# A change to a kernel

A Trainium2 kernel in Tile for eight cores. Each change is traced through the code before it is run; then its result is given, and at the end why.

## The inputs

From the reference program:

~~~python
kernel_name = 'mk_flamingo_gated_d1_seqx_r4_4e4fe0'
~~~

The reference program's inputs, by name, type and shape, before any split over the cores:

~~~text
x: bfloat16 [2, 1024, 256]
ctx_768: bfloat16 [2, 64, 192]
g_xattn: bfloat16 [1]
g_ffn: bfloat16 [1]
L0_xattn_g_x: bfloat16 [256]
L0_xattn_b_x: bfloat16 [256]
L0_xattn_g_c: bfloat16 [192]
L0_xattn_b_c: bfloat16 [192]
L0_xattn_Wq: bfloat16 [256, 1024]
L0_xattn_Wk: bfloat16 [192, 1024]
L0_xattn_Wv: bfloat16 [192, 1024]
L0_xattn_Wo: bfloat16 [1024, 256]
L0_ffn_router_w: bfloat16 [256, 8]
L0_ffn_router_b: bfloat16 [8]
L0_ffn_w1: bfloat16 [8, 256, 512]
L0_ffn_b1: bfloat16 [8, 512]
L0_ffn_w2: bfloat16 [8, 512, 256]
L0_ffn_b2: bfloat16 [8, 256]
L0_ffn_sw1: bfloat16 [2, 256, 512]
L0_ffn_sb1: bfloat16 [2, 512]
L0_ffn_sw2: bfloat16 [2, 512, 256]
L0_ffn_sb2: bfloat16 [2, 256]
~~~

## The kernel

This version passes the check below.

~~~python
import contextlib
import concourse.tile as tile
import concourse.bass as bass
from concourse import mybir
from concourse.libnrt import PhysicalAddress, get_dma_mask_from_physical, logical_to_physical_core_id
BF = mybir.dt.bfloat16
F32 = mybir.dt.float32
A = mybir.AluOpType
AF = mybir.ActivationFunctionType
AX = mybir.AxisListType
EPS = 1e-5
def input_shard_spec():
    return {
        "x": ("core_a", ("core_b", "hbm"), None),
        "ctx_768": ("core_a", None, None),
    }
def kernel(tc, ins, outs):
    nc = tc.nc
    out = outs[0]
    x_d, ctx_d = ins["x"], ins["ctx_768"]
    I = lambda n: ins["L0_xattn_" + n]
    Fi = lambda n: ins["L0_ffn_" + n]
    mm = nc.tensor.matmul
    V, S, G, T = nc.vector, nc.scalar, nc.gpsimd, nc.tensor
    SY = nc.sync
    with tc.sbuf_pool(name="sb", bufs=1) as sb:
        x_sb = sb.tile([128, 2, 256], BF, name="x_sb")
        SY.dma_start(out=x_sb[:], in_=x_d[0].rearrange("(p t) d -> p t d", t=2))
        c_sb = sb.tile([64, 192], BF, name="c_sb")
        S.dma_start(out=c_sb[:], in_=ctx_d[0])
        vx = sb.tile([128, 2, 2], F32, name="vx")
        vc = sb.tile([96, 2, 2], F32, name="vc")
        vcb = sb.tile([96, 2, 2], BF, name="vcb")
        for i in range(2):
            G.dma_start(out=vx[:, i, :], in_=I(("g_x", "b_x")[i])[:].rearrange("(p j) -> p j", j=2))
        wq = sb.tile([128, 2, 1024], BF, name="wq")
        SY.dma_start(out=wq[:], in_=I("Wq").rearrange("(p j) m -> p j m", j=2))
        for i in range(2):
            SY.dma_start(out=vcb[:, i, :], in_=I(("g_c", "b_c")[i])[:].rearrange("(p j) -> p j", j=2))
        wk = sb.tile([96, 2, 1024], BF, name="wk")
        SY.dma_start(out=wk[:], in_=I("Wk").rearrange("(p j) m -> p j m", j=2))
        tgr = sb.tile([128, 2], BF, name="tgr")
        SY.dma_start(out=tgr[:, 0:1], in_=ins["g_xattn"][:].unsqueeze(0).broadcast_to([128, 1]))
        SY.dma_start(out=tgr[:, 1:2], in_=ins["g_ffn"][:].unsqueeze(0).broadcast_to([128, 1]))
        wv = sb.tile([96, 2, 1024], BF, name="wv")
        SY.dma_start(out=wv[:], in_=I("Wv").rearrange("(p j) m -> p j m", j=2))
        wo = sb.tile([128, 8, 256], BF, name="wo")
        for hf in range(2):
            SY.dma_start(out=wo[64 * hf:64 * hf + 64],
                         in_=I("Wo")[512 * hf:512 * hf + 512].rearrange("(q p) d -> p q d", p=64))
        warm = sb.tile([128, 512], BF, name="warm")
        V.memset(warm[:], 0.0)
        epst = sb.tile([128, 2], F32, name="epst")
        V.memset(epst[:, 0:1], EPS * EPS)
        V.memset(epst[:, 1:2], EPS)
        idb = sb.tile([128, 128], BF, name="idb")
        V.memset(idb[:], 1.0)
        G.affine_select(out=idb[:], in_=idb[:], pattern=[[-1, 128]], compare_op=A.is_equal,
                        fill=0.0, base=0, channel_multiplier=1)
        mhalf = sb.tile([128, 2], F32, name="mhalf")
        G.memset(mhalf[:], -0.5)
        iota = sb.tile([128, 8], F32, name="iota")
        G.iota(iota[:], pattern=[[1, 8]], base=0, channel_multiplier=0, allow_small_or_imprecise_dtypes=True)
        blk = sb.tile([128, 128], BF, name="blk")
        V.memset(blk[:], 0.0)
        V.memset(blk[0:64, 0:64], 1.0)
        V.memset(blk[64:128, 64:128], 1.0)
        vB = sb.tile([128, 8, 128], BF, name="vB")
        V.memset(vB[:], 0.0)
        cT = sb.tile([10, 256], BF, name="cT")
        G.memset(cT[:], 1.0)
        every = sb.tile([128, 2, 7, 256], BF, name="every")
        V.memset(every[:, 0], 0.0)
        negm = sb.tile([128, 2, 2, 64], BF, name="negm")
        V.memset(negm[:], 0.0)
        sel0 = sb.tile([128, 8], BF, name="sel0")
        sel = sb.tile([128, 4, 2, 64], BF, name="sel")
        G.tensor_tensor(out=sel0[:], in0=idb[:, 0:8], in1=idb[:, 64:72], op=A.add)
        G.tensor_copy(out=sel[:], in_=sel0[:].rearrange("p (a b) -> p b a", a=2).unsqueeze(3).broadcast_to([128, 4, 2, 64]))
        G.memset(every[:, 1], 0.0)
        S.preload_act_table_set("natural_log_exp_and_others")
        rbb = sb.tile([128, 8], BF, name="rbb")
        SY.dma_start(out=rbb[:], in_=Fi("router_b")[:].unsqueeze(0).broadcast_to([128, 8]))
        rw = sb.tile([128, 2, 8], BF, name="rw")
        SY.dma_start(out=rw[:], in_=Fi("router_w").rearrange("(p j) e -> p j e", j=2))
        b1r = sb.tile([10, 512], BF, name="b1r")
        SY.dma_start(out=b1r[0:2, :], in_=Fi("sb1")[:])
        SY.dma_start(out=b1r[2:10, :], in_=Fi("b1")[:])
        w1s = sb.tile([128, 2, 2, 512], BF, name="w1s")
        SY.dma_start(out=w1s[:], in_=Fi("sw1").rearrange("e (p j) h -> p e j h", j=2))
        b2r = sb.tile([10, 256], BF, name="b2r")
        SY.dma_start(out=b2r[0:8, :], in_=Fi("b2")[:])
        SY.dma_start(out=b2r[8:10, :], in_=Fi("sb2")[:])
        w2s = sb.tile([128, 2, 4, 256], BF, name="w2s")
        SY.dma_start(out=w2s[:], in_=Fi("sw2").rearrange("e (k p) d -> p e k d", p=128))
        w1t, w2t = [], []
        for g in range(4):
            a = sb.tile([128, 2, 2, 512], BF, name=f"w1_{g}")
            b = sb.tile([128, 2, 4, 256], BF, name=f"w2_{g}")
            SY.dma_start(out=a[:], in_=Fi("w1")[2 * g:2 * g + 2].rearrange("e (p j) h -> p e j h", j=2))
            SY.dma_start(out=b[:], in_=Fi("w2")[2 * g:2 * g + 2].rearrange("e (k p) d -> p e k d", p=128))
            w1t.append(a)
            w2t.append(b)
        W1 = lambda e: w1s[:, e] if e < 2 else w1t[(e - 2) // 2][:, e % 2]
        W2 = lambda e: w2s[:, e] if e < 2 else w2t[(e - 2) // 2][:, e % 2]
        def stats(src, dst, nm):
            np_ = src.shape[0]
            st = sb.tile([np_, 6], F32, name=nm + "st")
            V.bn_stats(out=st[:], in_=src)
            V.bn_aggr(out=dst, in_=st[:])
        E = mybir.EngineType
        with tc.psum_pool(name="psA", bufs=1) as ps, contextlib.ExitStack() as order:
            def bank(nm, shape=(128, 512), dt=F32, tag="b", bufs=4):
                return ps.tile(list(shape), dt, name=nm, tag=tag, bufs=bufs)
            def small(nm, shape, dt):
                return ps.tile(list(shape), dt, name=nm, tag="tr", bufs=3)
            idle = bank("idle", tag="f", bufs=1)
            def fill(n, cols=128):
                for _ in range(n):
                    mm(idle[:, 0:cols], lhsT=warm[:, 0:128], rhs=warm[:, 0:cols], start=True, stop=True)
            def rstd(mv, scale, eps):
                ln = sb.tile(list(mv.shape), F32, name="ln")
                S.activation(out=ln[:], in_=mv, func=AF.Ln, scale=scale, bias=eps)
                S.activation(out=mv, in_=ln[:], func=AF.Exp, scale=-0.5)
            order.enter_context(tc.manual_schedule(engines={E.PE, E.DVE, E.Activation}))
            fill(8, 512)
            mvx = sb.tile([128, 2, 2], F32, name="mvx")
            mvc = sb.tile([64, 2], F32, name="mvc")
            xn = sb.tile([128, 2, 256], BF, name="xn")
            xnT = sb.tile([128, 2, 256], BF, name="xnT")
            cn = sb.tile([64, 192], BF, name="cn")
            cnT = sb.tile([96, 2, 64], BF, name="cnT")
            stx = sb.tile([128, 2, 6], F32, name="stx")
            def norm_x(t):
                V.tensor_scalar(out=xn[:, t, :], in0=x_sb[:, t, :], scalar1=mvx[:, t, 0:1], scalar2=mvx[:, t, 1:2],
                                op0=A.subtract, op1=A.mult)
            def turn_x(t):
                px = [small("px", [128, 128], BF) for j in range(2)]
                for j in range(2):
                    T.transpose(out=px[j][:], in_=xn[:, t, j::2], identity=idb[:])
                V.tensor_scalar(out=xnT[:, 0, t * 128:(t + 1) * 128], in0=px[0][:],
                                scalar1=vx[:, 0, 0:1], scalar2=vx[:, 1, 0:1], op0=A.mult, op1=A.add)
                S.activation(out=xnT[:, 1, t * 128:(t + 1) * 128], in_=px[1][:], func=AF.Identity,
                             bias=vx[:, 1, 1:2], scale=vx[:, 0, 1:2])
            G.tensor_copy(out=vc[:], in_=vcb[:])
            V.bn_stats(out=stx[:, 0, :], in_=x_sb[:, 0, :])
            V.bn_aggr(out=mvx[:, 0, :], in_=stx[:, 0, :])
            rstd(mvx[:, 0, 1:2], 1.0 + EPS, epst[:, 0:1])
            stats(c_sb[:], mvc[:], "c")
            rstd(mvc[:, 1:2], 1.0, epst[0:64, 1:2])
            V.bn_stats(out=stx[:, 1, :], in_=x_sb[:, 1, :])
            norm_x(0)
            V.bn_aggr(out=mvx[:, 1, :], in_=stx[:, 1, :])
            V.tensor_scalar(out=cn[:], in0=c_sb[:], scalar1=mvc[:, 0:1], scalar2=mvc[:, 1:2],
                            op0=A.subtract, op1=A.mult)
            turn_x(0)
            rstd(mvx[:, 1, 1:2], 1.0 + EPS, epst[:, 0:1])
            qT = sb.tile([128, 8, 256], BF, name="qT")
            kT = sb.tile([128, 8, 64], BF, name="kT")
            def queries(t, half, evac):
                pq = bank("pq", (128, 4, 128))
                for i in range(4):
                    m = half * 4 + i
                    for j in range(2):
                        mm(pq[:, i, :], lhsT=wq[:, j, m * 128:(m + 1) * 128], rhs=xnT[:, j, t * 128:(t + 1) * 128],
                           start=(j == 0), stop=(j == 1))
                for i in range(0, 4, 4 // len(evac)):
                    n = 4 // len(evac)
                    m = half * 4 + i
                    evac[i // n](out=qT[:, m:m + n, t * 128:(t + 1) * 128], in_=pq[:, i:i + n, :])
            def keys():
                pk = bank("pk", (128, 8, 64))
                for m in range(8):
                    for j in range(2):
                        mm(pk[:, m, :], lhsT=wk[:, j, m * 128:(m + 1) * 128], rhs=cnT[:, j, :],
                           start=(j == 0), stop=(j == 1))
                S.copy(out=kT[:], in_=pk[:])
            def values(hh, evac):
                pv = small("pv", [128, 512], F32)
                r = slice(64 * hh, 64 * hh + 64)
                for j in range(2):
                    mm(pv[r, :], lhsT=cnT[:, j, :], rhs=wv[:, j, hh * 512:(hh + 1) * 512], start=(j == 0),
                       stop=(j == 1), tile_position=(0, 64 * hh))
                return lambda: evac(out=vB[r, :, r], in_=pv[r, :].rearrange("p (a b) -> p a b", b=64))
            pc = small("pc", [96, 2, 64], BF)
            for j in range(2):
                T.transpose(out=pc[:, j, :], in_=cn[:, j::2], identity=idb[0:64, 0:64])
            for j in range(2):
                V.tensor_scalar(out=cnT[:, j, :], in0=pc[:, j, :], scalar1=vc[:, 0, j:j + 1],
                                scalar2=vc[:, 1, j:j + 1], op0=A.mult, op1=A.add)
            queries(0, 0, [S.copy])
            norm_x(1)
            queries(0, 1, [V.tensor_copy])
            keys()
            turn_x(1)
            nmT = sb.tile([128, 2, 128], BF, name="nmT")
            aT = sb.tile([128, 2, 2, 4, 128], BF, name="aT")
            oT = sb.tile([128, 2, 4, 256], BF, name="oT")
            oS = sb.tile([128, 2, 4, 2, 64], BF, name="oS")
            psm, pT, pd, po, ls, sS = {}, {}, {}, {}, {}, {}
            def scores(t, parities):
                for s in parities:
                    psm[t, s] = bank("psm", (128, 8, 64))
                for p in range(8):
                    for s in parities:
                        r = slice(64 * s, 64 * s + 64)
                        mm(psm[t, s][:, p, :], lhsT=qT[r, p, t * 128:(t + 1) * 128], rhs=kT[r, p, :],
                           start=True, stop=True, tile_position=(64 * s, 0))
            def row_max(t, s):
                V.tensor_reduce(out=negm[:, t, s, 0:8], in_=psm[t, s][:], axis=AX.X, op=A.max, negate=True)
            def turn_max(t, s, evac):
                pn = small("pn", [64, 128], BF)
                T.transpose(out=pn[:], in_=negm[:, t, s], identity=idb[:])
                evac(out=nmT[64 * s:64 * s + 64, t, :], in_=pn[:])
            def scores_T(t, s):
                pT[t, s] = bank("pT", (128, 4, 128))
                r = slice(64 * s, 64 * s + 64)
                for m in range(4):
                    for hf in range(2):
                        mm(pT[t, s][64 * hf:64 * hf + 64, m, :], lhsT=kT[r, hf * 4 + m, :],
                           rhs=qT[r, hf * 4 + m, t * 128:(t + 1) * 128], start=(m == 0), stop=False,
                           tile_position=(64 * s, 64 * hf), skip_group_check=True)
            def probs(t, s):
                for m in range(4):
                    mm(pT[t, s][:, m, :], lhsT=sel[64 * s:64 * s + 64, m].rearrange("p a b -> p (a b)"),
                       rhs=nmT[64 * s:64 * s + 64, t, :], start=False, stop=(m == 3), tile_position=(64 * s, 0),
                       skip_group_check=True)
            def exps(t, s):
                S.activation(out=aT[:, t, s], in_=pT[t, s][:], func=AF.Exp, scale=0.125)
            def sums(t, s):
                pd[t, s] = small("pd", [128, 4, 128], F32)
                mm(pd[t, s][:], lhsT=blk[:], rhs=aT[:, t, s], start=True, stop=True)
            def weigh(t, s):
                po[t, s] = bank("po", (128, 4, 128))
                for m in range(4):
                    mm(po[t, s][:, m, :], lhsT=vB[:, 2 * m + s, :], rhs=aT[:, t, s, m, :], start=True, stop=True)
            def weigh_rows(t):
                pd[t] = small("pd", [128, 2, 4, 2], F32)
                for s in range(2):
                    for m in range(4):
                        mm(pd[t][:, s, m, :], lhsT=aT[:, t, s, m, :], rhs=blk[:, ::64], start=True, stop=True)
                for s in range(2):
                    po[t, s] = small("po", [128, 4, 2, 64], F32)
                    for m in range(4):
                        mm(po[t, s][:, m], lhsT=aT[:, t, s, m, :], rhs=vB[:, 2 * m + s, :], start=True, stop=True)
                recs = sb.tile([128, 2, 4, 2], F32, name="recs")
                V.reciprocal(out=recs[:], in_=pd[t][:])
                for s in range(2):
                    V.tensor_tensor(out=oS[:, s], in0=po[t, s][:], in1=recs[:, s].unsqueeze(3).broadcast_to([128, 4, 2, 64]),
                                    op=A.mult)
            def turn_rows(t, s, evac):
                pt = small("pt", [128, 4, 128], BF)
                for m in range(4):
                    T.transpose(out=pt[:, m, :], in_=oS[:, s, m].rearrange("p a b -> p (a b)"), identity=idb[:])
                evac(out=oT[:, s, :, t * 128:(t + 1) * 128], in_=pt[:])
            def log_sums(t, s):
                ls[t, s] = sb.tile([128, 4, 128], F32, name=f"ls{t}{s}")
                S.activation(out=ls[t, s][:], in_=pd[t, s][:], func=AF.Ln)
            def take_sums(t, s):
                sS[t, s] = sb.tile([128, 4, 128], F32, name=f"sS{t}{s}")
                S.activation(out=sS[t, s][:], in_=ls[t, s][:], func=AF.Exp, scale=-1.0)
            def normalize(t, s):
                V.tensor_tensor(out=oT[:, s, :, t * 128:(t + 1) * 128], in0=po[t, s][:], in1=sS[t, s][:], op=A.mult)
            x2 = sb.tile([128, 2, 256], F32, name="x2")
            xfT = sb.tile([128, 2, 256], BF, name="xfT")
            mvf = sb.tile([128, 2, 2], F32, name="mvf")
            pw = {}
            def project(t, s):
                if s == 0:
                    pw[t] = bank("pw", (128, 256), tag="f", bufs=1) if t == 0 else small("pw", [128, 256], F32)
                for m in range(4):
                    mm(pw[t][:], lhsT=oT[:, s, m, t * 128:(t + 1) * 128], rhs=wo[:, 2 * m + s, :],
                       start=(s == 0 and m == 0), stop=(s == 1 and m == 3))
            def residual(t):
                V.scalar_tensor_tensor(out=x2[:, t, :], in0=pw[t][:], scalar=tg[:, 0:1], in1=x_sb[:, t, :],
                                       op0=A.mult, op1=A.add)
            def moments(t):
                stats(x2[:, t, :], mvf[:, t, :], f"f{t}")
                V.tensor_scalar(out=mvf[:, t, 1:2], in0=mvf[:, t, 1:2], scalar1=EPS, scalar2=None, op0=A.add)
                G.tensor_tensor(out=mvf[:, t, 1:2], in0=mvf[:, t, 1:2], in1=mhalf[:, 0:1], op=A.pow)
            xfs = {}
            def norm(t):
                xfs[t] = sb.tile([128, 256], BF, name=f"xf{t}")
                V.tensor_scalar(out=xfs[t][:], in0=x2[:, t, :], scalar1=mvf[:, t, 0:1], scalar2=mvf[:, t, 1:2],
                                op0=A.subtract, op1=A.mult)
            def turn_norm(t, evac):
                pf = small("pf", [128, 2, 128], BF)
                for j in range(2):
                    T.transpose(out=pf[:, j, :], in_=xfs[t][:, j::2], identity=idb[:])
                evac(out=xfT[:, :, t * 128:(t + 1) * 128], in_=pf[:])
            tg = sb.tile([128, 2], F32, name="tg")
            htg2 = sb.tile([128, 1], F32, name="htg2")
            gdum = sb.tile([128, 1], F32, name="gdum")
            b1T = sb.tile([128, 4, 10], F32, name="b1T")
            def tanh_gates():
                V.tensor_scalar(out=tg[:], in0=tg[:], scalar1=1.0, scalar2=None, op0=A.add)
                V.reciprocal(out=tg[:], in_=tg[:])
                V.tensor_scalar(out=tg[:], in0=tg[:], scalar1=-2.0, scalar2=1.0, op0=A.mult, op1=A.add)
                V.tensor_scalar(out=htg2[:], in0=tg[:, 1:2], scalar1=0.5, scalar2=None, op0=A.mult)
            scores(0, (0, 1))
            row_max(0, 0)
            row_max(0, 1)
            values(0, S.copy)()
            scores_T(0, 0)
            turn_max(0, 0, S.copy)
            take_v = values(1, V.tensor_copy)
            turn_max(0, 1, V.tensor_copy)
            V.tensor_scalar(out=tg[:], in0=tgr[:], scalar1=40.0, scalar2=None, op0=A.min)
            S.activation(out=tg[:], in_=tg[:], func=AF.Exp, scale=2.0)
            take_v()
            probs(0, 0)
            exps(0, 0)
            scores_T(0, 1)
            probs(0, 1)
            exps(0, 1)
            tanh_gates()
            sums(0, 0)
            log_sums(0, 0)
            fill(3)
            sums(0, 1)
            log_sums(0, 1)
            take_sums(0, 0)
            queries(1, 0, [V.tensor_copy])
            weigh(0, 0)
            take_sums(0, 1)
            normalize(0, 0)
            weigh(0, 1)
            queries(1, 1, [S.copy])
            pbt = small("pbt", [128, 4, 10], BF)
            for k in range(4):
                T.transpose(out=pbt[:, k, :], in_=b1r[0:10, k * 128:(k + 1) * 128], identity=idb[0:10, 0:10])
            normalize(0, 1)
            V.tensor_copy(out=b1T[:], in_=pbt[:])
            project(0, 0)
            scores(1, (0, 1))
            row_max(1, 0)
            project(0, 1)
            scores_T(1, 0)
            turn_max(1, 0, S.copy)
            residual(0)
            stats(x2[:, 0, :], mvf[:, 0, :], "f0")
            rstd(mvf[:, 0, 1:2], 1.0, epst[:, 1:2])
            row_max(1, 1)
            probs(1, 0)
            exps(1, 0)
            norm(0)
            scores_T(1, 1)
            turn_max(1, 1, S.copy)
            turn_norm(0, V.tensor_copy)
            acc = sb.tile([128, 2, 256], F32, name="acc")
            outb = sb.tile([128, 2, 256], BF, name="outb")
            comb = sb.tile([128, 2, 8], F32, name="comb")
            with tc.sbuf_pool(name="hb", bufs=6) as hb:
                hs = {}
                def gelu(e, h, ph, ks):
                    for i, k in enumerate(ks):
                        S.activation(out=h[:, k, :], in_=ph[:, i, :], func=AF.Gelu, bias=b1T[:, k, e:e + 1])
                def up(e, t=None, later=False):
                    n = 256 if t is None else 128
                    rhs = xfT[:] if t is None else xfT[:, :, t * 128:(t + 1) * 128]
                    hs[e, t] = h = hb.tile([128, 4, n], BF, name="h", tag="h")
                    per = 512 // n
                    for q in range(4 // per):
                        ph = bank("ph", (128, per, n))
                        for i in range(per):
                            k = q * per + i
                            for j in range(2):
                                mm(ph[:, i, :], lhsT=W1(e)[:, j, k * 128:(k + 1) * 128], rhs=rhs[:, j, :],
                                   start=(j == 0), stop=(j == 1))
                        if later:
                            return lambda: gelu(e, h, ph, range(per))
                        gelu(e, h, ph, range(q * per, q * per + per))
                cbs, rt = {}, {}
                def router(t):
                    pr = small("prt", [128, 8], F32)
                    for j in range(2):
                        mm(pr[:], lhsT=xfT[:, j, t * 128:(t + 1) * 128], rhs=rw[:, j, :], start=(j == 0), stop=(j == 1))
                    gt = sb.tile([128, 8], F32, name=f"gt{t}")
                    V.tensor_tensor(out=gt[:], in0=pr[:], in1=rbb[:], op=A.add)
                    mx = sb.tile([128, 8], F32, name=f"mx{t}")
                    V.max(out=mx[:], in_=gt[:])
                    ix = sb.tile([128, 8], mybir.dt.uint32, name=f"ix{t}")
                    V.max_index(out=ix[:], in_max=mx[:], in_values=gt[:])
                    ixf = sb.tile([128, 2], F32, name=f"ixf{t}")
                    V.tensor_copy(out=ixf[:], in_=ix[:, 0:2])
                    rt[t] = mx, ixf, sb.tile([128, 4], F32, name=f"pe{t}")
                    V.tensor_scalar(out=rt[t][2][:, 0:1], in0=mx[:, 0:1], scalar1=mx[:, 1:2], scalar2=None, op0=A.subtract)
                def weights(t):
                    mx, ixf, pe = rt[t]
                    S.activation(out=pe[:, 1:2], in_=pe[:, 0:1], func=AF.Tanh, scale=0.5)
                    V.tensor_scalar(out=pe[:, 2:3], in0=pe[:, 1:2], scalar1=0.5, scalar2=0.5, op0=A.mult, op1=A.add)
                    V.tensor_scalar(out=pe[:, 3:4], in0=pe[:, 1:2], scalar1=-0.5, scalar2=0.5, op0=A.mult, op1=A.add)
                    o1 = sb.tile([128, 8], F32, name=f"o1{t}")
                    V.tensor_scalar(out=o1[:], in0=iota[:], scalar1=ixf[:, 0:1], scalar2=pe[:, 2:3], op0=A.is_equal, op1=A.mult)
                    o2 = sb.tile([128, 8], F32, name=f"o2{t}")
                    V.tensor_scalar(out=o2[:], in0=iota[:], scalar1=ixf[:, 1:2], scalar2=pe[:, 3:4], op0=A.is_equal, op1=A.mult)
                    V.tensor_tensor(out=o1[:], in0=o1[:], in1=o2[:], op=A.add)
                    V.tensor_scalar(out=comb[:, t, :], in0=o1[:], scalar1=tg[:, 1:2], scalar2=None, op0=A.mult)
                    cbs[t] = cb = sb.tile([128, 8], BF, name=f"cb{t}")
                    V.tensor_scalar(out=cb[:], in0=o1[:], scalar1=2.0, scalar2=None, op0=A.mult)
                def turn_comb(t):
                    pct = small("pct", [8, 128], BF)
                    T.transpose(out=pct[:], in_=cbs[t][:], identity=idb[:])
                    V.tensor_copy(out=cT[0:8, t * 128:(t + 1) * 128], in_=pct[:])
                def shared(t):
                    mm(ysh[:, t, :], lhsT=cT[:, t * 128:(t + 1) * 128], rhs=b2r[:], start=False, stop=True,
                       skip_group_check=True)
                    V.scalar_tensor_tensor(out=acc[:, t, :], in0=ysh[:, t, :], scalar=htg2[:, 0:1], in1=acc[:, t, :],
                                           op0=A.mult, op1=A.add)
                ysh = bank("ysh", (128, 2, 256), tag="f", bufs=1)
                def down(e, to=None):
                    y = ysh if e < 2 else small("y", [128, 2, 256], F32)
                    ts = range(2) if to is None else [to]
                    for t in ts:
                        h = hs[e, to]
                        c0 = t * 128 if to is None else 0
                        for k in range(4):
                            mm(y[:, t, :], lhsT=h[:, k, c0:c0 + 128], rhs=W2(e)[:, k, :],
                               start=(k == 0 and (e > 1 or (e == 0 and t == 0))), stop=(k == 3 and e > 1), skip_group_check=True)
                    for t in ts:
                        if e > 1:
                            dst = outb if e == 9 else acc
                            V.scalar_tensor_tensor(out=dst[:, t, :], in0=y[:, t, :], scalar=comb[:, t, e - 2:e - 1],
                                                   in1=(x2 if e == 2 else acc)[:, t, :], op0=A.mult, op1=A.add)
                first = up(0, 0, later=True)
                router(0)
                probs(1, 1)
                exps(1, 1)
                S.activation(out=gdum[:], in_=aT[:, 1, 1, 3, 127:128], func=AF.Gelu)
                first()
                up(1, 0)
                weigh_rows(1)
                up(2, 0)
                turn_rows(1, 0, V.tensor_copy)
                down(0, 0)
                turn_rows(1, 1, V.tensor_copy)
                up(3, 0)
                weights(0)
                down(1, 0)
                project(1, 0)
                project(1, 1)
                residual(1)
                moments(1)
                norm(1)
                work = [(e, 0) for e in range(2, 6)] + [(e, 1) for e in range(6)] + [(6, None), (7, None)] \
                    + [(e, t) for t in range(2) for e in (8, 9)]
                for i, w in enumerate(work):
                    if i + 2 < len(work):
                        up(*work[i + 2])
                    down(*w)
                    if w == (3, 0):
                        turn_norm(1, V.tensor_copy)
                    if w == (4, 0):
                        turn_comb(0)
                        router(1)
                    if w == (5, 0):
                        shared(0)
                    if w == (0, 1):
                        weights(1)
                    if w == (2, 1):
                        turn_comb(1)
                    if w == (3, 1):
                        shared(1)
                order.close()
        out_r = out[:, :, :].flatten().rearrange("(r p t d) -> t p r d", r=8, p=128, t=2)
        with tc.collective(replica_groups=[list(range(8))], shared_outs=[every[:]], sems=2) as cc:
            for arm in tc.SwitchCoreId([mybir.EngineType.Pool], n=128):
                rank = arm.logical % 8
                first = arm.logical - rank
                dst = logical_to_physical_core_id(first)
                pa = PhysicalAddress.from_phys(dst)
                if rank:
                    mask = get_dma_mask_from_physical(arm.pa.phys, dst)
                    for t in range(2):
                        cc.remote_dma(every[:, t, rank - 1, :], outb[:, t, :], remote_sem=cc.sems[t],
                                      pid=pa.pnc, routing_id=pa.rid, dma_engine_mask=mask)
                else:
                    cc.wait_entry_barrier(synchronizes=[every[:]])
                    for t in range(2):
                        inc = sum(get_dma_mask_from_physical(logical_to_physical_core_id(first + r), dst).bit_count()
                                  for r in range(1, 8))
                        cc.wait_inc(cc.sems[t], inc, acquire=[every[:, t]])
        for t in range(2):
            nc.scalar.dma_start(out=out_r[t, :, 0, :], in_=outb[:, t, :])
            nc.sync.dma_start(out=out_r[t, :, 1:8, :], in_=every[:, t])
~~~

## The check

Each version is built for the chip and then run in the instruction-level simulator with its race detector on. The run must end, and the outputs must be finite and agree with the reference within bounds. A version can fail by a data race, a semaphore race, a deadlock, NaN or inf, wrong values, a read of memory that it has not written, or a refusal by the build. The simulator fills memory that was never written with NaN and refuses most reads of bytes that still belong to an earlier tile. Tile gives a tile its slot at its first write; tiles of one tag take their slots in the order in which the code first writes them, while other ready work may be reordered; a deadlock over slots is found when the kernel is built.

## Change 1, to the kernel above

~~~diff
--- before.py
+++ after.py
@@ -332,9 +332,9 @@
             normalize(0, 1)
             V.tensor_copy(out=b1T[:], in_=pbt[:])
             project(0, 0)
+            project(0, 1)
             scores(1, (0, 1))
             row_max(1, 0)
-            project(0, 1)
             scores_T(1, 0)
             turn_max(1, 0, S.copy)
             residual(0)
@@ -345,8 +345,12 @@
             exps(1, 0)
             norm(0)
             scores_T(1, 1)
+            fill(5)
             turn_max(1, 1, S.copy)
+            fill(5)
             turn_norm(0, V.tensor_copy)
+            probs(1, 1)
+            exps(1, 1)
             acc = sb.tile([128, 2, 256], F32, name="acc")
             outb = sb.tile([128, 2, 256], BF, name="outb")
             comb = sb.tile([128, 2, 8], F32, name="comb")
@@ -385,9 +389,11 @@
                     V.tensor_copy(out=ixf[:], in_=ix[:, 0:2])
                     rt[t] = mx, ixf, sb.tile([128, 4], F32, name=f"pe{t}")
                     V.tensor_scalar(out=rt[t][2][:, 0:1], in0=mx[:, 0:1], scalar1=mx[:, 1:2], scalar2=None, op0=A.subtract)
+                def squash(t):
+                    pe = rt[t][2]
+                    S.activation(out=pe[:, 1:2], in_=pe[:, 0:1], func=AF.Tanh, scale=0.5)
                 def weights(t):
                     mx, ixf, pe = rt[t]
-                    S.activation(out=pe[:, 1:2], in_=pe[:, 0:1], func=AF.Tanh, scale=0.5)
                     V.tensor_scalar(out=pe[:, 2:3], in0=pe[:, 1:2], scalar1=0.5, scalar2=0.5, op0=A.mult, op1=A.add)
                     V.tensor_scalar(out=pe[:, 3:4], in0=pe[:, 1:2], scalar1=-0.5, scalar2=0.5, op0=A.mult, op1=A.add)
                     o1 = sb.tile([128, 8], F32, name=f"o1{t}")
@@ -422,11 +428,10 @@
                             dst = outb if e == 9 else acc
                             V.scalar_tensor_tensor(out=dst[:, t, :], in0=y[:, t, :], scalar=comb[:, t, e - 2:e - 1],
                                                    in1=(x2 if e == 2 else acc)[:, t, :], op0=A.mult, op1=A.add)
+                S.activation(out=gdum[:], in_=aT[:, 1, 1, 3, 127:128], func=AF.Gelu)
                 first = up(0, 0, later=True)
                 router(0)
-                probs(1, 1)
-                exps(1, 1)
-                S.activation(out=gdum[:], in_=aT[:, 1, 1, 3, 127:128], func=AF.Gelu)
+                squash(0)
                 first()
                 up(1, 0)
                 weigh_rows(1)
@@ -456,6 +461,7 @@
                     if w == (5, 0):
                         shared(0)
                     if w == (0, 1):
+                        squash(1)
                         weights(1)
                     if w == (2, 1):
                         turn_comb(1)
~~~

### Trace

1. The diff in order.
 - Hunk 1: `project(0, 1)` moves ahead of `scores(1, (0, 1))`. It touches `pw[0]` (tag "f") and reads `oT[:, 1, ...]` and `wo`.
 - Hunk 2: two `fill(5)` calls, each five matmuls into `idle[:, 0:128]` (tag "f"). `probs(1, 1)` and `exps(1, 1)` also arrive here, touching `pT[1, 1]` (tag "b") and `aT[:, 1, 1]`.
 - Hunk 3: the Tanh moves from `weights` into a new `squash(t)`, on `pe[:, 0:2]`.
 - Hunk 4: the `gdum` Gelu moves up, the old probs/exps calls go, and `squash(0)` is added.
 - Hunk 5: `squash(1)` goes before `weights(1)`.

2. Hunk 1. Does `project(0, 1)` read `oT` before it is written? `oT[:, 1, :, 0:128]` is written by `normalize(0, 1)`, printed three lines earlier on Vector. The eight matmuls now run contiguously, with start at s=0, m=0 and stop at s=1, m=3. `residual(0)` still follows. No `fill` stands between the two halves, so the accumulation group is whole.

3. Hunk 2, the moved probabilities. `probs(1, 1)` needs `nmT[64:128, 1, :]`, written by `turn_max(1, 1, S.copy)`, and `pT[1, 1]`, opened by `scores_T(1, 1)`; both come before it. For tag "b" with four slots, the tiles before `psm[1,0]` are pq(1,0), po(0,0), po(0,1) and pq(1,1). Their readers, a Vector copy, `normalize(0,0)`, `normalize(0,1)` and a Scalar copy, all precede `scores(1, ...)`. The four tiles psm[1,0], psm[1,1], pT[1,0] and pT[1,1] then fit. The first `ph` needs psm[1,0], read by `row_max(1, 0)`, already issued. Tag "b" closes.

4. Hunk 2, the fills. Which tile do they write, and who holds its slot? `idle = bank("idle", tag="f", bufs=1)` is created once, and `fill` captures that name. Tag "f" has one slot, and three tiles use it: `idle`, `pw[0]` (`bank("pw", (128, 256), tag="f", bufs=1) if t == 0`) and `ysh`.
 - First trip: `fill(8, 512)` is the first write of `idle`, so `idle` takes the slot.
 - Middle: `fill(3)` writes the same tile, between `log_sums(0, 0)` and `sums(0, 1)`.
 - Next: `project(0, 0)` first writes `pw[0]`, which needs the slot to be free of `idle`.
 - Last: the two new `fill(5)` calls write `idle` ten more times, after `scores_T(1, 1)` and after `turn_max(1, 1, S.copy)`.

5. Before the change the last access of `idle` was `fill(3)`, ahead of `project(0, 0)` on the same PE stream, so its release could precede `pw[0]`. A tile's release depends on all its accessors. After the change those accessors include the ten matmuls behind `scores_T(1, 1)`.

6. Could the scheduler move these fills ahead of `project(0, 0)`? `order.enter_context(tc.manual_schedule(engines={E.PE, E.DVE, E.Activation}))` covers PE, and `order.close()` comes only after the work loop. PE therefore keeps written order: the first matmul of `project(0, 0)` stands ahead of the new fills. That matmul waits for the release of `idle`; the release waits for the fills; the fills wait behind the matmul. That is a cycle with one slot and no alternative bank.

7. Could another bank serve? "b" has 4 slots, "tr" 3 and "f" 1, which makes all 8 PSUM banks, and tag "f" is fixed at `bufs=1`. The cycle stands on every schedule. `ysh`, third on the tag, would have come after `residual(0)` and is never reached.

8. Hunks 3 to 5. `squash(t)` reads `rt[t][2][:, 0:1]`. `router(0)` writes it one line before `squash(0)`; `router(1)` runs at `w == (4, 0)`, before `squash(1)` at `(0, 1)`. `weights(0)` and `weights(1)` read `pe[:, 1:2]` after the matching squash. The early `gdum` reads `aT[:, 1, 1, 3, 127:128]`, written by `exps(1, 1)`, now ahead of it on Scalar. All operands are SBUF fp32 or bf16, legal for Scalar. These close.

9. Weighing: the moved reads all have earlier writers. The new fills revive a tile whose only slot `pw[0]` must take earlier in the same ordered stream. Slot cycles are detected while building, so the forecast is a deadlock reported by the build, ahead of any numeric check.

Verdict before the run: it deadlocks (chance of passing: 3 in 100).

### Result

The version deadlocked.

~~~text
concourse.bass_interp.DeadlockException: Deadlock detected!
Tile pw_410 (needed by I-411, InstMatmult from kernel.py::272) is waiting for a slot of tag 'f' of pool 'psA' (bufs=1); all of that tag's slots are held by idle_183.
If the tiles on a line above must be live at the same time, raise bufs= for their tag or give some of them another tag.
Core 0, ins I-412, InstMatmult from kernel.py::272 deadlocked waiting for instruction I-411, InstMatmult from kernel.py::272 to start in instruction I-412
Core 0, ins I-413, InstMatmult from kernel.py::272 deadlocked waiting for instruction I-412, InstMatmult from kernel.py::272 to start in instruction I-413
Core 0, ins I-421, InstMatmult from kernel.py::207 deadlocked waiting for instruction I-418, InstMatmult from kernel.py::272 to start in instruction I-421
Core 0, ins I-422, InstMatmult from kernel.py::207 deadlocked waiting for instruction I-421, InstMatmult from kernel.py::207 to start in instruction I-422
Core 0, ins I-423, InstMatmult from kernel.py::207 deadlocked waiting for instruction I-421, InstMatmult from kernels/tile_own_1
~~~

## Why change 1 failed

Another version passed the same check. Against the failing version:

~~~diff
--- before.py
+++ after.py
@@ -114,10 +114,10 @@
                 return ps.tile(list(shape), dt, name=nm, tag=tag, bufs=bufs)
             def small(nm, shape, dt):
                 return ps.tile(list(shape), dt, name=nm, tag="tr", bufs=3)
-            idle = bank("idle", tag="f", bufs=1)
+            idle = [bank("idle", tag="f", bufs=1)]
             def fill(n, cols=128):
                 for _ in range(n):
-                    mm(idle[:, 0:cols], lhsT=warm[:, 0:128], rhs=warm[:, 0:cols], start=True, stop=True)
+                    mm(idle[-1][:, 0:cols], lhsT=warm[:, 0:128], rhs=warm[:, 0:cols], start=True, stop=True)
             def rstd(mv, scale, eps):
                 ln = sb.tile(list(mv.shape), F32, name="ln")
                 S.activation(out=ln[:], in_=mv, func=AF.Ln, scale=scale, bias=eps)
@@ -345,6 +345,7 @@
             exps(1, 0)
             norm(0)
             scores_T(1, 1)
+            idle.append(bank("idle2", tag="f", bufs=1))
             fill(5)
             turn_max(1, 1, S.copy)
             fill(5)
~~~

Tag "f" of pool `psA` has one slot (`bufs=1`). `idle` takes it at `fill(8, 512)`. `pw[0]`, made in `project(0, 0)` by `bank("pw", (128, 256), tag="f", bufs=1)`, needs the same slot, which frees only after the last access of `idle`. The change adds two `fill(5)` calls after `scores_T(1, 1)`, and these ten matmuls write `idle` again.

`tc.manual_schedule` includes `E.PE` and stays open until `order.close()`, so PE keeps the written order. The first matmul of `project(0, 0)` waits for `idle` to be released, the release waits for the late fills, and the fills stand behind that matmul. The message names this wait: `pw_410`, needed by I-411, waits for tag 'f', held by `idle_183`. I-412 and the rest queue behind it.

The repair makes `idle` a list, appends a new tile `idle2` on the same tag before the late fills, and lets `fill` write `idle[-1]`. The first tile then ends at `fill(3)`, `pw[0]` takes the slot, and `idle2` follows once `residual(0)`, written earlier, has read `pw[0]`. `ysh` comes last. The cycle is cured, not hidden. The rule that a tile's release depends on all its accessors comes from Tile's rules, and the message agrees.

On a chip. The build stops while the instructions are being ordered, so no program exists and nothing reaches a chip.

The trace in hindsight. Steps 4 to 6 decided it: the captured name `idle`, one slot shared by three tiles, and PE held to written order. The recounts hold: two calls of five make ten late matmuls, and 4 + 3 + 1 slots make 8 banks. The four tag "b" tiles in step 3 also check, with pq(1,0), po(0,0), po(0,1), pq(1,1) before the four score tiles. The result settles that the late fills keep `idle` alive across `project(0, 0)`. Whether the moved Tanh and `probs(1, 1)` are sound was left to reading; the passing version keeps those edits and passes the simulator.

To carry over. When a change adds a later write to a tile whose tag has `bufs=1`, list every tile of that tag in code order and check that none is first written between the tile's old last access and the new one, above all on an engine kept in written order.
